# A change to a kernel

A Trainium2 kernel in raw Bass. Each change is traced through the code before it is run; then its result is given, and at the end why.

## The inputs

From the reference program:

~~~python
kernel_name = 'mk_adj_preln_d2_adj_r2_da2dc6'
_drawn_inputs = setup_inputs
def setup_inputs(seed: int=0):
    np.random.seed(seed)
    _w = jnp.asarray
    def _rec_inputs():
        import jax
        import jax.numpy as jnp
        _gk = jax.random.key(seed)
        x = -0.0002037 + 1 * jax.random.normal(jax.random.fold_in(_gk, 1), (5000, 128), jnp.float32)
        _a = jax.random.bernoulli(jax.random.fold_in(_gk, 2), 0.0004, (5000, 5000))
        _a = jnp.logical_or(_a, jnp.swapaxes(_a, -1, -2))
        _a = jnp.logical_or(_a, jnp.eye(5000, dtype=bool))
        _af = _a.astype(jnp.float32)
        adj = _af
        return (x, adj)
    x, adj = _rec_inputs()
    def _L0_gnn_setup():
        import jax, jax.numpy as jnp
        import numpy as np
        N = 5000
        F = 128
        C = 16
        AL = 0.1
        EPS = 1e-12
        key = jax.random.key(seed)
        k1, k2, k3, k4 = jax.random.split(key, 4)
        A = (jax.random.uniform(k1, (N, N)) > 0.99).astype(jnp.float32)
        x = jax.random.normal(k2, (N, F), dtype=jnp.float32)
        h0 = jax.random.normal(k3, (N, F), dtype=jnp.float32)
        labels = jax.random.randint(k4, (N,), 0, C)
        y = jax.nn.one_hot(labels, C, dtype=jnp.float32)
        return {'input': x, 'A': A, 'h0': h0, 'y': y}
    _L0_gnn_all = _L0_gnn_setup()
    _L0_gnn_in = {k: v for k, v in _L0_gnn_all.items() if k in ('h0', 'y')}
    del _L0_gnn_all
    def _L1_gnn_setup():
        import jax, jax.numpy as jnp
        import numpy as np
        N = 5000
        NFEAT = 128
        NHID = 128
        key = jax.random.key(seed)
        k1, k2, k3, k4 = jax.random.split(key, 4)
        x = jax.random.normal(k1, (N, NFEAT), dtype=jnp.float32)
        adj = jax.random.uniform(k2, (N, N), dtype=jnp.float32)
        stdv = 1.0 / np.sqrt(NHID)
        weight = jax.random.uniform(k3, (2 * NFEAT, NHID), dtype=jnp.float32, minval=-stdv, maxval=stdv)
        bias = jax.random.uniform(k4, (NHID,), dtype=jnp.float32, minval=-stdv, maxval=stdv)
        return {'x': x, 'adj': adj, 'weight': weight, 'bias': bias}
    _L1_gnn_all = _L1_gnn_setup()
    _L1_gnn_in = {k: v for k, v in _L1_gnn_all.items() if k in ('weight', 'bias')}
    del _L1_gnn_all
    return {'x': x, 'adj': adj, 'L0_gnn_h0': _L0_gnn_in['h0'], 'L0_gnn_y': _L0_gnn_in['y'], 'L1_gnn_weight': _L1_gnn_in['weight'], 'L1_gnn_bias': _L1_gnn_in['bias']}
def setup_inputs(seed=0):
    import zlib
    import numpy as np
    out = dict(_drawn_inputs(seed))
    spreads = {}
    factors = {'L1_gnn_bias': 3.172}
    for name, (base, spread) in spreads.items():
        noise = np.random.default_rng([zlib.crc32(name.encode()), seed]).standard_normal(out[name].shape)
        drawn = base * np.exp(spread * noise) if base else spread * noise
        out[name] = jnp.asarray(drawn.astype(out[name].dtype))
    for name, factor in factors.items():
        out[name] = (out[name] * factor).astype(out[name].dtype)
    return out
~~~

## The kernel

This version passes the check below. Parts that the changes do not touch are left out, as marked.

~~~python
from contextlib import ExitStack
import concourse.bass as bass
from concourse import mybir
F32 = mybir.dt.float32
F16 = mybir.dt.float16
BF16 = mybir.dt.bfloat16
F8 = mybir.dt.float8e4
U8 = mybir.dt.uint8
U32 = mybir.dt.uint32
I32 = mybir.dt.int32
ALU = mybir.AluOpType
ACT = mybir.ActivationFunctionType
AX = mybir.AxisListType
P = 128
LN_EPS = 1e-5
L1_EPS = 1e-12
ALPHA = 0.1
def binary_path(nc, x, adj, h0, y, weight, bias, out, unfit):
    N, F = x.shape
    C = y.shape[1]
    FULL = N // P
    REST = N - FULL * P
    TILES = FULL + 1
    SIDE = 4
    WIDE = SIDE * P
    STRIPS = TILES // SIDE
    LAST = STRIPS - 1
    CHUNK = 8
    CHUNKS = TILES // CHUNK
    BANKS = 4
    MASKS = 4
    SLOTS = 8
    LAG = 3
    SUM = 2 * F + 1
# ... lines 35 to 40 stand in the diff
    def parts(s):
        return [nodes_of(SIDE * s + a) if isinstance(s, int) else P for a in range(SIDE)]
    def wide(s):
        return sum(parts(s))
    ctx = ExitStack()
    with ctx:
        def sb(name, shape, dt=F32):
            return ctx.enter_context(nc.sbuf_tensor(name, shape, dt))
        def bank(name):
            return ctx.enter_context(nc.psum_tensor(name, [P, WIDE], F32))
        def sem(name):
            return ctx.enter_context(nc.semaphore(name))
        raw = sb("raw", [P, CHUNKS, SIDE, CHUNK * P])
        first = sb("first", [P, TILES, SUM], F16)
        second = sb("second", [P, TILES, 2 * F], F16)
        nodes = sb("nodes", [P, TILES, F])
        kept = sb("kept", [P, TILES, WIDE], F8)
        label_row = sb("label_row", [P, TILES * P], BF16)
        mask = sb("mask", [P, MASKS, WIDE], BF16)
        masked = sb("masked", [P, SLOTS, WIDE], F8)
        sums = sb("sums", [P, SIDE, SUM])
        labels = sb("labels", [P, TILES, C])
# ... lines 63 to 75 stand in the diff
        equal = sb("equal", [P, TILES])
        some_all = sb("some_all", [P, STRIPS, TILES])
# ... lines 78 to 84 stand in the diff
        bad = sb("bad", [P, 4])
        real = sb("real", [P, 1])
        kept_dram = nc.dram_tensor("kept_dram", [STRIPS, P, TILES, WIDE], U8, kind="Internal").ap()
        h0_stage = second[:, :, :].bitcast(F32)
        spare = raw[:, :, :, :].rearrange("p c a f -> p (c a f)")[:, KEPT * TILES * WIDE // 4:]
        own, own_t, support_t, partial, result = (spare[:, k * WIDE:(k + 1) * WIDE] for k in range(5))
        inner, outer = (spare[:, k * WIDE:k * WIDE + STRIPS * TILES] for k in (5, 6))
        kept_slots = raw[:, :, :, :].rearrange("p c a f -> p (c a f)").bitcast(F8)
        def kept_slot(k):
            return kept_slots[:, k * TILES * WIDE:(k + 1) * TILES * WIDE].rearrange("p (t i) -> p t i", i=WIDE)
# ... lines 95 to 117 stand in the diff
        joined = sem("joined")
        turned = sem("turned")
        kept_ready = sem("kept_ready")
        mask_made = sem("mask_made")
        masked_ready = sem("masked_ready")
        summed = sem("summed")
        counted = sem("counted")
        sums_copied = sem("sums_copied")
        norm_ready = sem("norm_ready")
# ... lines 127 to 132 stand in the diff
        supported = sem("supported")
        product = sem("product")
        result_ready = sem("result_ready")
        stored = sem("stored")
        pool_counts = sem("pool_counts")
        product_read = sem("product_read")
        added = sem("added")
        passed = {e: sem(f"passed_{e}") for e in ("sp", "pe", "act", "v", "pool")}
# ... lines 141 to 143 left out
        def by_tile(ap):
            return ap[0:FULL * P, :].rearrange("(t p) f -> p t f", p=P)
# ... lines 146 to 151 left out
        def over_strips2(eng, body, after_first=None):
            body(LAST, 0, 0, SIDE - 1)
            if after_first:
                after_first()
            with eng.Fori(0, LAST // KEPT) as r:
                for k in range(KEPT):
                    body(r * KEPT + k, r * KEPT + (k + 1), r, k)
        def first_of(s):
            return isinstance(s, int) and s == 0
# ... lines 161 to 174 left out
            return ap[:, :, :].rearrange("p s t -> p (s t)")
        def chunk_columns(c):
            return c * CHUNK * P, min(N, (c + 1) * CHUNK * P)
# ... lines 178 to 188 stand in the diff
                    sp.dma_start(raw[:, c, 0:full, 0:hi - lo],
                                 adj[bass.ds(s * WIDE, full * P), lo:hi].rearrange("(a p) f -> p a f", p=P)
                                 ).then_inc(raw_in[c], 16)
                    if full < SIDE:
                        sp.dma_start(raw[0:REST, c, full, 0:hi - lo], adj[FULL * P:N, lo:hi]).then_inc(raw_in[c], 16)
# ... lines 194 to 199 stand in the diff
                sp.dma_start(b_all[:, :], bias.rearrange("(o n) -> o n", o=1).to_broadcast([P, F])
                             ).then_inc(w_loaded, 16)
                def strip(s):
                    for c in range(CHUNKS):
                        sp.wait_ge(turned, s * TILES + (c + 1) * CHUNK)
                        if not isinstance(s, int) or s < LAST:
                            load(s + 1, c)
                            sp.wait_ge(kept_ready, s * TILES + (c + 1) * CHUNK)
                            sp.sem_inc(passed["sp"], 1)
                            sp.dma_start(kept_dram[bass.ds(s, 1), :, c * CHUNK:(c + 1) * CHUNK, :]
                                         .rearrange("s p t i -> p (s t) i"),
                                         kept[:, c * CHUNK:(c + 1) * CHUNK, :].bitcast(U8)).then_inc(spilled[c], 16)
# ... lines 212 to 223 left out
                sp.dma_start(out[FULL * P:N, :], result[0:REST, full * F:SIDE * F]).then_inc(stored, 16)
                def again(r, more):
                    for k in range(KEPT):
                        s = r * KEPT + k
                        sp.wait_ge(result_ready, s + 2)
# ... lines 229 to 233 left out
                    again(r, True)
                again(LAST // KEPT - 1, False)
                sp.wait_ge(stored, 16 * (LAST + 2))
# ... lines 237 to 248 stand in the diff
                    c = j // CHUNK
                    if j % CHUNK == 0:
                        pe.wait_ge(raw_in[c], s * 16 + (16 if not isinstance(s, int) or s < LAST else 32))
                    pe.wait_ge(masked_ready, s * TILES + (j + 1))
                    col = (j % CHUNK) * P
                    for a, n in enumerate(parts(s)):
                        last = nc.tensor.transpose(turn_ps[j % BANKS][0:nodes_of(j), a * P:a * P + n],
                                                   raw[0:n, c, a, col:col + nodes_of(j)], ident[0:n, 0:n])
                    last.then_inc(turned, 1)
                def multiply(s, j):
                    pe.wait_ge(masked_ready, s * TILES + (j + 1 + BANKS))
                    if j % SIDE == 0 and isinstance(s, int) and s == 0:
                        pe.wait_ge(split, j // SIDE + 1)
                    if j == 0 and not (isinstance(s, int) and s == 0):
                        pe.wait_ge(sums_copied, s * SIDE)
                    pe.sem_inc(passed["pe"], 1)
                    for a, n in enumerate(parts(s)):
                        last = nc.tensor.matmul(sum_ps[a][0:n, 0:SUM], masked[:, j % SLOTS, a * P:a * P + n],
                                                first[:, j, :], start=j == 0, stop=j == TILES - 1)
                    last.then_inc(summed, 1)
                for j in range(LAG):
                    turn(0, j)
                def strip(s):
                    for j in range(TILES):
                        if j + LAG < TILES:
                            turn(s, j + LAG)
                        elif not isinstance(s, int) or s < LAST:
# ... lines 276 to 321 stand in the diff
                                         ACT.Copy).then_inc(label_rows, 1)
# ... lines 323 to 332 stand in the diff
                        last = nc.scalar.activation(target[0:rows, tiles, 0:F],
                                                    scaled[0:rows, buffer, lo * F:(lo + n) * F]
                                                    .rearrange("p (a f) -> p a f", f=F), ACT.Copy)
                    last.then_inc(high_ready, 1)
# ... lines 337 to 344 stand in the diff
                    for j in range(TILES):
                        if j % CHUNK == 0:
                            act.wait_ge(counted, s * CHUNKS + (j // CHUNK + 1))
                            if not first_of(s):
                                act.wait_ge(spilled[j // CHUNK], s * 16)
                        act.wait_ge(turned, s * TILES + (j + 1))
                        act.sem_inc(passed["act"], 1)
# ... lines 352 to 355 left out
                        if first_of(s):
                            if j % SIDE == 1 and j // SIDE + 2 < STRIPS:
                                k = j // SIDE + 2
                                rectify(k, k % 2, first, k)
# ... lines 360 to 366 stand in the diff
                            if j == 28:
                                rectify(s + (STRIPS - 1), 0, second, s - 1)
                over_strips(act, strip)
                copy_sums(LAST)
                act.wait_ge(varied, STRIPS + 1)
                nc.scalar.activation(spread[:, 0:SIDE], variance[:, 0:SIDE], ACT.Sqrt, bias=eps[:]).then_inc(rooted, 1)
                rectify(2 * STRIPS - 1, 0, second, LAST)
                def strip2(s, q, r, k):
                    act.wait_ge(own_turned, q + 1)
                    nc.scalar.activation(own_t[:, :], turn_ps[0][:, :], ACT.Copy, scale=1.0 / SCALE).then_inc(operands, 1)
                    act.wait_ge(supported, q + 1)
                    nc.scalar.activation(support_t[:, 0:wide(s)], sum_ps[k][:, 0:wide(s)], ACT.Copy,
                                         scale=1.0 / SCALE).then_inc(operands, 1)
                over_strips2(act, strip2)
            @block.vector
            def _(v):
                done = [0]
                def link(instruction):
                    done[0] += 1
                    instruction.then_inc(vector_steps, 1)
                    v.wait_ge(vector_steps, done[0])
                v.wait_ge(constants, CONSTANTS)
                v.wait_ge(y_loaded, 32)
                link(nc.vector.tensor_scalar(hot[:, :, :], labels[:, :, :], 1.0, None, ALU.is_equal))
                weighted = scaled[:, :, :].rearrange("p a f -> p (a f)")[:, 0:TILES * C].rearrange("p (t c) -> p t c", c=C)
                link(nc.vector.tensor_tensor(weighted, hot[:, :, :],
# ... lines 393 to 443 stand in the diff
                    step = [0]
                    def link(instruction):
                        step[0] += 1
                        instruction.then_inc(vector_steps, 1)
                        v.wait_ge(vector_steps, (s - 1) * LINKS + (before + step[0]))
                    for j in range(TILES):
                        if j % CHUNK == 0:
                            v.wait_ge(counted, s * CHUNKS + (j // CHUNK + 1))
                        v.wait_ge(kept_ready, s * TILES + (j + 1))
                        v.wait_ge(summed, s * TILES + (j + 1))
# ... lines 454 to 458 left out
                        else:
                            v.sem_inc(passed["v"], 1)
                        r = nodes_of(j)
                        nc.vector.scalar_tensor_tensor(
# ... lines 463 to 483 stand in the diff
                            last = f(*piece)
                        return last
                    def cols(ap, rows, lo, n):
# ... lines 487 to 489 left out
                    v.wait_ge(product, q * 2 + 1)
                    each(lambda rows, tiles, lo, n: nc.vector.tensor_tensor(
                        cols(partial, rows, lo, n), cols(turn_ps[1], rows, lo, n),
                        b_all[0:rows, :].unsqueeze(1).to_broadcast([rows, n, F]), ALU.add)).then_inc(added, 1)
                    v.wait_ge(added, q * 3 + 1)
                    v.wait_ge(product, q * 2 + 2)
# ... lines 496 to 530 left out
            def _(pool):
                constant = [0]
                def known(instruction):
                    constant[0] += 1
                    instruction.then_inc(constants, 1)
# ... lines 536 to 558 stand in the diff
                def link(instruction):
                    done[0] += 1
                    instruction.then_inc(pool_steps, 1)
# ... lines 562 to 575 stand in the diff
                    pool.wait_ge(high_ready, index + 1)
                    pool.sem_inc(passed["pool"], 1)
                    for rows, tiles, lo, n in pieces(s, target is second):
                        last = nc.gpsimd.tensor_tensor(target[0:rows, tiles, F:2 * F],
                                                       buffered(buffer)[0:rows, lo:lo + n, :],
                                                       target[0:rows, tiles, 0:F], ALU.subtract)
                    last.then_inc(split, 1)
# ... lines 583 to 596 stand in the diff
                    cols = slice(c * CHUNK, (c + 1) * CHUNK)
                    nc.gpsimd.tensor_copy(some_all[:, s, cols], some[:, cols]).then_inc(pool_counts, 1)
                    nc.gpsimd.tensor_copy(equal_all[:, s, cols], equal[:, cols]).then_inc(pool_counts, 1)
                    pool.wait_ge(pool_counts, s * (2 * CHUNKS) + 2 * (c + 1))
                    pool.sem_inc(counted, 1)
                def linker(s):
                    step = [0]
# ... lines 604 to 610 stand in the diff
                    pool.wait_ge(norm_ready, s + 1)
                    pool.sem_inc(passed["pool"], 1)
                    tiles = bass.ds(s * SIDE, SIDE)
                    link(nc.gpsimd.tensor_tensor(buffered(1), sums[:, :, 0:F], sums[:, :, F:2 * F], ALU.add))
                    link(nc.gpsimd.tensor_tensor(buffered(1), buffered(1),
                                                 norm[:, :].unsqueeze(2).to_broadcast([P, SIDE, F]), ALU.mult))
                    nc.gpsimd.tensor_tensor(nodes[:, tiles, :], nodes[:, tiles, :], buffered(1),
                                            ALU.add).then_inc(x1_ready, 1)
                def moments_to_variance(s, link):
                    pool.wait_ge(moments, s + 1)
                    pool.sem_inc(passed["pool"], 1)
# ... lines 622 to 660 stand in the diff
                    tiles = bass.ds(s * SIDE, SIDE)
                    nc.gpsimd.tensor_tensor(own.rearrange("p (a f) -> p a f", f=F), second[:, tiles, 0:F], second[:, tiles, F:2 * F],
                                            ALU.add).then_inc(own_joined, 1)
                over_strips2(pool, strip2)
def general_path(nc, x, adj, h0, y, weight, bias, out, guard):
    N, F = x.shape
    C = y.shape[1]
    FULL = N // P
    REST = N - FULL * P
    TILES = FULL + 1
    GROUP = 4
    GROUPS = TILES // GROUP
    SLOTS = 2
# ... lines 674 to 676 left out
    with ctx:
        def sb(name, shape):
            return ctx.enter_context(nc.sbuf_tensor("g_" + name, shape, F32))
        def bank(name):
            return ctx.enter_context(nc.psum_tensor("g_" + name, [P, GROUP * P], F32))
        def sem(name):
            return ctx.enter_context(nc.semaphore("g_" + name))
        raw = sb("raw", [P, N])
        nodes = sb("nodes", [P, TILES, F])
        start = sb("start", [P, TILES, F])
        hidden = sb("hidden", [P, TILES, F])
        labels = sb("labels", [P, TILES, C])
# ... lines 689 to 692 left out
        stats = sb("stats", [P, TILES, 6])
        mean = sb("mean", [P, TILES])
        variance = sb("variance", [P, TILES])
        apart = sb("apart", [P, TILES])
        spread = sb("spread", [P, TILES])
        inverse = sb("inverse", [P, TILES])
        l1_norm = sb("l1_norm", [P, 1])
        l1_inverse = sb("l1_inverse", [P, 1])
        scaled = sb("scaled", [P, F])
        own = sb("own", [P, F])
        own_t = sb("own_t", [F, P])
        support_t = sb("support_t", [F, P])
        w = sb("w", [F, 2, F])
        b_row = sb("b_row", [1, F])
        ones = sb("ones", [P, P])
        ident = sb("ident", [P, P])
        eps = sb("eps", [P, 1])
        adj_ps = [bank(f"adj_ps{i}") for i in range(SLOTS)]
        mask_ps = [bank(f"mask_ps{i}") for i in range(SLOTS)]
        sum_ps = bank("sum_ps")
# ... lines 713 to 715 left out
        constants = sem("constants")
        loaded = sem("loaded")
        raw_loaded = sem("raw_loaded")
        label_turned = sem("label_turned")
# ... lines 720 to 722 left out
        summed = sem("summed")
# ... lines 724 to 730 left out
        product = sem("product")
# ... lines 732 to 738 left out
        def by_tile(ap):
            return ap[0:FULL * P, :].rearrange("(t p) f -> p t f", p=P)
        with nc.Block() as block:
            @block.gpsimd
            def _(pool):
                with guard(pool):
# ... lines 745 to 749 left out
                    nc.gpsimd.affine_select(out=ident[:], in_=ones[:], compare_op=ALU.is_equal, fill=0.0,
                                            base=0, pattern=[[-1, P]], channel_multiplier=1).then_inc(constants, 1)
# ... lines 752 to 769 left out
            def _(pe):
                with guard(pe):
                    pe.wait_ge(constants, 5)
                    pe.wait_ge(loaded, 16 * LOADS)
                    for g in range(GROUPS):
                        if g >= SLOTS:
                            pe.wait_ge(label_copied, g - SLOTS + 1)
                        for b in range(GROUP):
                            k = g * GROUP + b
                            last = nc.tensor.transpose(adj_ps[g % SLOTS][0:C, b * P:b * P + rows(k)],
# ... lines 780 to 848 left out
                            def link(instruction):
                                step[0] += 1
                                instruction.then_inc(vector_steps, 1)
                                v.wait_ge(vector_steps, t * per_tile[0] + (before + step[0]))
# ... lines 853 to 855 left out
                            def link(instruction):
                                step[0] += 1
                                instruction.then_inc(vector_steps, 1)
                                v.wait_ge(vector_steps, before + step[0])
# ... lines 860 to 867 left out
                        def link(instruction):
                            done[0] += 1
                            instruction.then_inc(vector_steps, 1)
                            v.wait_ge(vector_steps, done[0])
# ... lines 872 to 978 left out
~~~

## The check

Each version is built for the chip and then run in the instruction-level simulator with its race detector on. The run must end, and the outputs must be finite and agree with the reference within bounds. A version can fail by a data race, a semaphore race, a deadlock, NaN or inf, wrong values, a read of memory that it has not written, or a refusal by the build. The simulator fills memory that was never written with NaN and refuses most reads of bytes that still belong to an earlier tile.

## Change 1, to the kernel above

~~~diff
--- before.py
+++ after.py
@@ -35,6 +35,8 @@
     SCALE = 4096.0
     OTHER = 2.0 ** -12
     ROUND = 1.5 * 2.0 ** 23
+    X_PIECES = 4
+    PIECE = TILES // X_PIECES
     KEPT = 3
     def nodes_of(t):
         return P if t < FULL else REST
@@ -63,13 +65,14 @@
         hot = sb("hot", [P, TILES, C])
         classes = sb("classes", [P, C])
         label = sb("label", [P, TILES])
-        diagonal = sb("diagonal", [P, 2, WIDE], BF16)
+        label_t = sb("label_t", [TILES, P], BF16)
         stats = sb("stats", [P, TILES, 6])
         mean = sb("mean", [P, TILES])
         variance = sb("variance", [P, TILES])
         apart = sb("apart", [P, TILES])
         spread = sb("spread", [P, TILES])
-        inverse = sb("inverse", [P, TILES])
+        gain = sb("gain", [P, TILES])
+        offset = sb("offset", [P, TILES])
         scaled = sb("scaled", [P, 2, WIDE])
         norm = sb("norm", [P, SIDE])
         some = sb("some", [P, TILES])
@@ -78,7 +81,8 @@
         equal_all = sb("equal_all", [P, STRIPS, TILES])
         ident = sb("ident", [P, P])
         ones = sb("ones", [P, P])
-        ones16 = sb("ones16", [P, P], BF16)
+        tenth = sb("tenth", [P, 1])
+        ident16 = sb("ident16", [TILES, TILES], BF16)
         w = sb("w", [F, 2, F])
         b_all = sb("b_all", [P, F])
         eps = sb("eps", [P, 1])
@@ -95,23 +99,23 @@
         turn_ps = [bank(f"turn_ps{i}") for i in range(BANKS)]
         sum_ps = [bank(f"sum_ps{i}") for i in range(SIDE)]
         constants = sem("constants")
-        CONSTANTS = 15
+        CONSTANTS = 16
         y_loaded = sem("y_loaded")
-        x_loaded = sem("x_loaded")
+        x_loaded = [sem(f"x_loaded{k}") for k in range(X_PIECES)]
         h0_loaded = sem("h0_loaded")
         w_loaded = sem("w_loaded")
         raw_in = [sem(f"raw_in{c}") for c in range(CHUNKS)]
         spilled = [sem(f"spilled{c}") for c in range(CHUNKS)]
         kept_in = [sem(f"kept_in{k}") for k in range(KEPT)]
         labelled = sem("labelled")
-        diagonals = sem("diagonals")
+        label_turned = sem("label_turned")
+        label_turn_copied = sem("label_turn_copied")
         spread_out = sem("spread_out")
         label_rows = sem("label_rows")
         moments = sem("moments")
         varied = sem("varied")
         rooted = sem("rooted")
         inverted = sem("inverted")
-        centred = sem("centred")
         rectified = sem("rectified")
         high_ready = sem("high_ready")
         split = sem("split")
@@ -127,6 +131,7 @@
         x1_ready = sem("x1_ready")
         vector_steps = sem("vector_steps")
         pool_steps = sem("pool_steps")
+        support_cleared = sem("support_cleared")
         own_joined = sem("own_joined")
         own_turned = sem("own_turned")
         operands = sem("operands")
@@ -178,11 +183,14 @@
         with nc.Block() as block:
             @block.sync
             def _(sp):
-                sp.wait_ge(constants, CONSTANTS)
                 sp.dma_start(labels[:, 0:FULL, :], by_tile(y)).then_inc(y_loaded, 16)
+                for k in range(X_PIECES):
+                    lo, hi = k * PIECE, min(FULL, (k + 1) * PIECE)
+                    sp.dma_start(nodes[:, lo:hi, :], x[lo * P:hi * P, :].rearrange("(t p) f -> p t f", p=P)
+                                 ).then_inc(x_loaded[k], 16)
+                sp.wait_ge(constants, 2)
                 sp.dma_start(labels[0:REST, FULL, :], y[FULL * P:N, :]).then_inc(y_loaded, 16)
-                sp.dma_start(nodes[:, 0:FULL, :], by_tile(x)).then_inc(x_loaded, 16)
-                sp.dma_start(nodes[0:REST, FULL, :], x[FULL * P:N, :]).then_inc(x_loaded, 16)
+                sp.dma_start(nodes[0:REST, FULL, :], x[FULL * P:N, :]).then_inc(x_loaded[X_PIECES - 1], 16)
                 def load(s, c):
                     lo, hi = chunk_columns(c)
                     full = sum(n == P for n in parts(s))
@@ -194,6 +202,7 @@
                 for c in range(CHUNKS):
                     load(0, c)
                 hs = h0_stage.rearrange("p t f -> p (t f)").rearrange("p (t f) -> p t f", f=F)
+                sp.wait_ge(constants, CONSTANTS)
                 sp.dma_start(hs[:, 0:FULL, :], by_tile(h0)).then_inc(h0_loaded, 16)
                 sp.dma_start(hs[0:REST, FULL, :], h0[FULL * P:N, :]).then_inc(h0_loaded, 16)
                 sp.dma_start(w[:, :, :], weight.rearrange("(k p) n -> p k n", p=F)).then_inc(w_loaded, 16)
@@ -237,12 +246,18 @@
             @block.tensor
             def _(pe):
                 pe.wait_ge(constants, CONSTANTS)
+                pe.wait_ge(labelled, 1)
+                nc.tensor.transpose(turn_ps[0][0:TILES, 0:P], label[:, :], ident[:, :]).then_inc(label_turned, 1)
+                pe.wait_ge(label_turn_copied, 1)
                 for g in range(STRIPS):
-                    pe.wait_ge(diagonals, g + 1)
                     if g >= SIDE:
                         pe.wait_ge(label_rows, g - SIDE + 1)
-                    nc.tensor.matmul(sum_ps[g % SIDE][:, :], ones16[:, :], diagonal[:, g % 2, :],
-                                     start=True, stop=True).then_inc(spread_out, 1)
+                    for a in range(SIDE):
+                        t = g * SIDE + a
+                        last = nc.tensor.matmul(sum_ps[g % SIDE][:, a * P:(a + 1) * P],
+                                                ident16[:, t:t + 1].to_broadcast([TILES, P]), label_t[:, :],
+                                                start=True, stop=True)
+                    last.then_inc(spread_out, 1)
                 pe.wait_ge(label_rows, STRIPS)
                 pe.sem_inc(summed, SLOTS)
                 def turn(s, j):
@@ -276,46 +291,62 @@
                             turn(s + 1, j + LAG - TILES)
                         multiply(s, j)
                 over_strips(pe, strip, LAST - 1)
-                def strip2(s, q, r, source, support_ps):
+                def turn_own(q):
                     pe.wait_ge(own_joined, q + 1)
+                    pe.sem_inc(passed["pe"], 1)
                     for a in range(SIDE):
                         last = nc.tensor.transpose(turn_ps[0][:, a * P:(a + 1) * P], own[:, a * P:(a + 1) * P], ident[:, :])
                     last.then_inc(own_turned, 1)
+                def multiply_own(q):
+                    pe.wait_ge(operands, q * 2 + 1)
                     if not first_of(q):
-                        pe.wait_ge(kept_in[source], r * 16 + 16)
-                    src = kept if first_of(q) else kept_slot(source)
+                        pe.wait_ge(product_read, q)
                     pe.sem_inc(passed["pe"], 1)
+                    for a in range(SIDE):
+                        last = nc.tensor.matmul(turn_ps[1][:, a * F:(a + 1) * F], own_t[:, a * P:(a + 1) * P],
+                                                w[:, 0, :], start=True, stop=True)
+                    last.then_inc(product, 1)
+                def finish(q):
+                    pe.wait_ge(operands, q * 2 + 2)
+                    pe.sem_inc(passed["pe"], 1)
+                    for a in range(SIDE):
+                        last = nc.tensor.matmul(turn_ps[2][:, a * F:(a + 1) * F], support_t[:, a * P:(a + 1) * P],
+                                                w[:, 1, :], start=True, stop=True)
+                    last.then_inc(product, 1)
+                def strip2(s, q, r, k):
+                    if not first_of(q):
+                        pe.wait_ge(kept_in[k], r * 16 + 16)
+                        pe.sem_inc(passed["pe"], 1)
+                    src = kept if first_of(q) else kept_slot(k)
                     for j in range(TILES):
                         if first_of(q) and j % SIDE == 0:
                             pe.wait_ge(split, STRIPS + j // SIDE + 1)
                         for part in range(2):
-                            last = nc.tensor.matmul(support_ps[:, 0:wide(s)], second[:, j, part * F:(part + 1) * F],
+                            last = nc.tensor.matmul(sum_ps[k][:, 0:wide(s)], second[:, j, part * F:(part + 1) * F],
                                                     src[:, j, 0:wide(s)],
                                                     start=j == 0 and part == 0, stop=j == TILES - 1 and part == 1)
-                        if j == CHUNK:
-                            pe.wait_ge(operands, q * 2 + 1)
-                            if not first_of(q):
-                                pe.wait_ge(product_read, q)
-                            for a, n in enumerate(parts(s)):
-                                own_product = nc.tensor.matmul(turn_ps[1][0:n, a * F:(a + 1) * F],
-                                                               own_t[:, a * P:a * P + n], w[:, 0, :],
-                                                               start=True, stop=True)
-                            own_product.then_inc(product, 1)
-                            pe.sem_inc(passed["pe"], 1)
+                        if not first_of(q):
+                            if j == SIDE:
+                                finish(q - 1)
+                            if j == CHUNK:
+                                turn_own(q)
+                            if j == 2 * CHUNK:
+                                multiply_own(q)
                     last.then_inc(supported, 1)
-                    pe.wait_ge(operands, q * 2 + 2)
-                    for a, n in enumerate(parts(s)):
-                        last = nc.tensor.matmul(turn_ps[2][0:n, a * F:(a + 1) * F], support_t[:, a * P:a * P + n],
-                                                w[:, 1, :], start=True, stop=True)
-                    last.then_inc(product, 1)
+                    if first_of(q):
+                        turn_own(q)
+                        multiply_own(q)
                 pe.wait_ge(w_loaded, 32)
-                over_strips2(pe, lambda s, q, r, k: strip2(s, q, r, k, sum_ps[k]))
+                over_strips2(pe, strip2)
+                finish(STRIPS - 1)
                 pe.wait_ge(bad_ready, 1)
                 nc.tensor.matmul(turn_ps[3][0:1, 0:1], bad[:, 3:4], ones[:, 0:1],
                                  start=True, stop=True).then_inc(bad_summed, 1)
             @block.scalar
             def _(act):
                 act.wait_ge(constants, CONSTANTS)
+                act.wait_ge(label_turned, 1)
+                nc.scalar.activation(label_t[:, :], turn_ps[0][0:TILES, 0:P], ACT.Copy).then_inc(label_turn_copied, 1)
                 for g in range(STRIPS):
                     act.wait_ge(spread_out, g + 1)
                     nc.scalar.activation(label_row[:, g * WIDE:(g + 1) * WIDE], sum_ps[g % SIDE][:, :],
@@ -323,10 +354,19 @@
                 act.wait_ge(varied, 1)
                 nc.scalar.activation(spread[:, :], variance[:, :], ACT.Sqrt, bias=eps[:]).then_inc(rooted, 1)
                 def rectify(index, buffer, target, s):
-                    act.wait_ge(centred, index + 1)
+                    if target is first:
+                        act.wait_ge(inverted, 1)
+                        if index >= 2:
+                            act.wait_ge(split, index - 1)
+                    else:
+                        act.wait_ge(inverted, s + 2)
+                        act.wait_ge(split, index)
                     act.sem_inc(passed["act"], 1)
-                    nc.scalar.activation(scaled[:, buffer, :], scaled[:, buffer, :], ACT.Relu,
-                                         scale=SCALE).then_inc(rectified, 1)
+                    for a in range(SIDE):
+                        k = s * SIDE + a if target is first else a
+                        last = nc.scalar.activation(scaled[:, buffer, a * F:(a + 1) * F], nodes[:, s * SIDE + a, :],
+                                                    ACT.Relu, bias=offset[:, k:k + 1], scale=gain[:, k:k + 1])
+                    last.then_inc(rectified, 1)
                     act.wait_ge(rectified, index + 1)
                     act.sem_inc(passed["act"], 1)
                     for rows, tiles, lo, n in pieces(s, target is second):
@@ -337,8 +377,9 @@
                 def copy_sums(s):
                     act.wait_ge(summed, (s + 1) * TILES + SLOTS)
                     act.wait_ge(x1_ready, s + 1)
-                    for a in range(0, 2):
-                        nc.scalar.activation(sums[:, a, :], sum_ps[a][:, 0:SUM], ACT.Copy).then_inc(sums_copied, 1)
+                    act.sem_inc(passed["act"], 1)
+                    for a, n in enumerate(parts(s)):
+                        nc.scalar.activation(sums[0:n, a, :], sum_ps[a][0:n, 0:SUM], ACT.Copy).then_inc(sums_copied, 1)
                 rectify(0, 0, first, 0)
                 rectify(1, 1, first, 1)
                 def strip(s):
@@ -360,7 +401,7 @@
                         else:
                             if j == 2:
                                 copy_sums(s - 1)
-                            if j == 16:
+                            if j == 22:
                                 act.wait_ge(varied, s + 1)
                                 nc.scalar.activation(spread[:, 0:SIDE], variance[:, 0:SIDE], ACT.Sqrt,
                                                      bias=eps[:]).then_inc(rooted, 1)
@@ -393,51 +434,40 @@
                                              classes[:, :].unsqueeze(1).to_broadcast([P, TILES, C]), ALU.mult))
                 nc.vector.reduce_sum(label[:, :], weighted, AX.X).then_inc(labelled, 1)
                 v.wait_ge(labelled, 1)
-                v.wait_ge(x_loaded, 32)
-                for t in range(TILES):
-                    last = nc.vector.bn_stats(stats[:, t, :], nodes[:, t, :])
+                v.sem_inc(masked_ready, BANKS)
+                for k in range(X_PIECES):
+                    v.wait_ge(x_loaded[k], 32 if k == X_PIECES - 1 else 16)
+                    for t in range(k * PIECE, (k + 1) * PIECE):
+                        last = nc.vector.bn_stats(stats[:, t, :], nodes[:, t, :])
                 link(last)
                 combine(nc.vector, link, TILES)
                 nc.vector.tensor_scalar(variance[:, :], variance[:, :], 1.0 / F, None, ALU.mult).then_inc(varied, 1)
+                def invert(link, k):
+                    link(nc.vector.reciprocal(gain[:, 0:k], spread[:, 0:k]))
+                    link(nc.vector.tensor_scalar(gain[:, 0:k], gain[:, 0:k], SCALE, None, ALU.mult))
+                    nc.vector.scalar_tensor_tensor(out=offset[:, 0:k], in0=mean[:, 0:k], scalar=-1.0, in1=gain[:, 0:k],
+                                                   op0=ALU.mult, op1=ALU.mult).then_inc(inverted, 1)
                 v.wait_ge(rooted, 1)
-                link(nc.vector.reciprocal(inverse[:, :], spread[:, :]))
-                def centre(k):
-                    if k >= 2:
-                        v.wait_ge(split, k - 1)
-                    for a in range(SIDE):
-                        t = k * SIDE + a
-                        last = nc.vector.tensor_scalar(scaled[:, k % 2, a * F:(a + 1) * F], nodes[:, t, :],
-                                                       mean[:, t:t + 1], inverse[:, t:t + 1],
-                                                       ALU.subtract, ALU.mult)
-                    last.then_inc(centred, 1)
-                centre(0)
-                centre(1)
-                v.sem_inc(masked_ready, BANKS)
+                invert(link, TILES)
                 before = done[0]
-                LINKS = 2
+                LINKS = 3
                 def make_mask(s, j):
                     nc.vector.tensor_scalar(mask[:, j % MASKS, :], label_row[:, bass.ds(s * WIDE, WIDE)],
                                             label[:, j:j + 1], OTHER, ALU.is_equal, ALU.max).then_inc(mask_made, 1)
-                def copy_sums(s, link):
-                    v.wait_ge(summed, (s + 1) * TILES + SLOTS)
-                    v.wait_ge(x1_ready, s + 1)
-                    for a in range(2, SIDE):
-                        n = parts(s)[a]
-                        nc.vector.tensor_copy(sums[0:n, a, :], sum_ps[a][0:n, 0:SUM]).then_inc(sums_copied, 1)
+                def norms(s, link):
                     v.wait_ge(sums_copied, (s + 1) * SIDE)
-                    link(nc.vector.tensor_scalar(norm[:, :], sums[:, :, SUM - 1], L1_EPS, None, ALU.max))
-                    link(nc.vector.reciprocal(norm[:, :], norm[:, :]))
-                    nc.vector.tensor_scalar(norm[:, :], norm[:, :], (1.0 - ALPHA) / SCALE, None,
-                                            ALU.mult).then_inc(norm_ready, 1)
+                    link(nc.vector.tensor_scalar(norm[:, :], sums[:, :, SUM - 1], L1_EPS, SCALE / (1.0 - ALPHA),
+                                                 ALU.max, ALU.mult))
+                    nc.vector.reciprocal(norm[:, :], norm[:, :]).then_inc(norm_ready, 1)
                 def moments_of(s):
                     v.wait_ge(x1_ready, s + 2)
                     v.sem_inc(passed["v"], 1)
                     for a in range(SIDE):
                         last = nc.vector.bn_stats(stats[:, a, :], nodes[:, s * SIDE + a, :])
                     last.then_inc(moments, 1)
-                def invert(s):
+                def reinvert(s, link):
                     v.wait_ge(rooted, s + 2)
-                    nc.vector.reciprocal(inverse[:, 0:SIDE], spread[:, 0:SIDE]).then_inc(inverted, 1)
+                    invert(link, SIDE)
                 v.wait_ge(label_rows, STRIPS)
                 make_mask(0, 0)
                 def strip(s):
@@ -463,21 +493,18 @@
                             out=masked[0:r, j % SLOTS, 0:wide(s)], in0=turn_ps[j % BANKS][0:r, 0:wide(s)],
                             scalar=1.0, in1=mask[0:r, j % MASKS, 0:wide(s)], op0=ALU.is_equal, op1=ALU.mult,
                             accum_out=equal[0:r, j:j + 1], saturate=False).then_inc(masked_ready, 1)
-                        if first_of(s):
-                            if j % SIDE == 1 and j // SIDE + 2 < STRIPS:
-                                centre(j // SIDE + 2)
-                        else:
-                            if j == 2:
-                                copy_sums(s - 1, link)
-                            if j == 12:
+                        if not first_of(s):
+                            if j == 5:
+                                norms(s - 1, link)
+                            if j == 14:
                                 moments_of(s - 1)
-                            if j == 20:
-                                invert(s - 1)
+                            if j == 25:
+                                reinvert(s - 1, link)
                 over_strips(v, strip)
                 done[0] = before + LINKS * LAST
-                copy_sums(LAST, link)
+                norms(LAST, link)
                 moments_of(LAST)
-                invert(LAST)
+                reinvert(LAST, link)
                 def strip2(s, q, r, k):
                     def each(f):
                         for piece in pieces(s, True):
@@ -536,23 +563,24 @@
                 def then(instruction):
                     known(instruction)
                     pool.wait_ge(constants, constant[0])
+                known(nc.gpsimd.memset(labels[:, FULL, :], 0.0))
                 known(nc.gpsimd.memset(nodes[:, FULL, :], 0.0))
-                known(nc.gpsimd.memset(second[:, FULL, :], 0.0))
-                known(nc.gpsimd.memset(labels[:, FULL, :], 0.0))
-                known(nc.gpsimd.memset(kept[:, FULL, :], 0.0))
+                known(nc.gpsimd.iota(classes[:, :], pattern=[[1, C]], base=0, channel_multiplier=0,
+                                     allow_small_or_imprecise_dtypes=True))
+                known(nc.gpsimd.memset(eps[:, :], LN_EPS))
+                then(nc.gpsimd.memset(ones[:, :], 1.0))
+                then(nc.gpsimd.affine_select(out=ident[:, :], in_=ones[:, :], compare_op=ALU.is_equal, fill=0.0,
+                                             base=0, pattern=[[-1, P]], channel_multiplier=1))
+                known(nc.gpsimd.tensor_copy(ident16[:, :], ident[0:TILES, 0:TILES]))
+                known(nc.gpsimd.memset(tenth[:, :], ALPHA))
                 known(nc.gpsimd.memset(some[:, :], 0.0))
                 known(nc.gpsimd.memset(equal[:, :], 0.0))
-                known(nc.gpsimd.memset(eps[:, :], LN_EPS))
-                known(nc.gpsimd.memset(ones16[:, :], 1.0))
-                known(nc.gpsimd.iota(classes[:, :], pattern=[[1, C]], base=0, channel_multiplier=0,
-                                     allow_small_or_imprecise_dtypes=True))
+                known(nc.gpsimd.memset(kept[:, FULL, :], 0.0))
+                known(nc.gpsimd.memset(second[:, FULL, :], 0.0))
                 then(nc.gpsimd.memset(real[:, :], 0.0))
                 known(nc.gpsimd.memset(real[0:REST, :], 1.0))
                 then(nc.gpsimd.memset(first[:, 0:FULL, SUM - 1], 1.0))
                 known(nc.gpsimd.tensor_copy(first[:, FULL, SUM - 1:SUM], real[:, :]))
-                then(nc.gpsimd.memset(ones[:, :], 1.0))
-                known(nc.gpsimd.affine_select(out=ident[:, :], in_=ones[:, :], compare_op=ALU.is_equal, fill=0.0,
-                                              base=0, pattern=[[-1, P]], channel_multiplier=1))
                 assert constant[0] == CONSTANTS
                 pool.wait_ge(constants, CONSTANTS)
                 done = [0]
@@ -562,14 +590,7 @@
                     pool.wait_ge(pool_steps, done[0])
                 pool.sem_inc(counted, CHUNKS)
                 pool.sem_inc(x1_ready, 1)
-                pool.wait_ge(labelled, 1)
-                for g in range(STRIPS):
-                    if g >= 2:
-                        pool.wait_ge(spread_out, g - 1)
-                    nc.gpsimd.tensor_tensor(diagonal[:, g % 2, :].rearrange("p (a q) -> p a q", q=P),
-                                            ident[:, :].unsqueeze(1).to_broadcast([P, SIDE, P]),
-                                            label[:, g * SIDE:(g + 1) * SIDE].unsqueeze(2).to_broadcast([P, SIDE, P]),
-                                            ALU.mult).then_inc(diagonals, 1)
+                stage = h0_stage.rearrange("p t f -> p (t f)").rearrange("p (t f) -> p t f", f=F)
                 def buffered(buffer):
                     return scaled[:, buffer, :].rearrange("p (a f) -> p a f", f=F)
                 def split_low(index, buffer, target, s):
@@ -583,14 +604,14 @@
                 for k in range(STRIPS):
                     split_low(k, k % 2, first, k)
                 pool.wait_ge(h0_loaded, 32)
-                stage = h0_stage.rearrange("p t f -> p (t f)").rearrange("p (t f) -> p t f", f=F)
-                for k in range(STRIPS):
-                    tiles = slice(k * SIDE, (k + 1) * SIDE)
-                    link(nc.gpsimd.tensor_scalar(stage[:, tiles, :], stage[:, tiles, :], ALPHA, None, ALU.mult))
-                    link(nc.gpsimd.tensor_tensor(nodes[:, tiles, :], nodes[:, tiles, :], stage[:, tiles, :], ALU.add))
-                link(nc.gpsimd.memset(second[:, FULL, :], 0.0))
                 before = done[0]
-                LINKS = 10
+                STARTED = 2
+                LINKS = 11
+                def add_start(s, link):
+                    tiles = bass.ds(s * SIDE, SIDE)
+                    link(nc.gpsimd.tensor_tensor(buffered(1), stage[:, tiles, :],
+                                                 tenth[:, :].unsqueeze(1).to_broadcast([P, SIDE, F]), ALU.mult))
+                    link(nc.gpsimd.tensor_tensor(nodes[:, tiles, :], nodes[:, tiles, :], buffered(1), ALU.add))
                 def put_counts(s, c):
                     pool.wait_ge(masked_ready, s * TILES + ((c + 1) * CHUNK + BANKS))
                     pool.sem_inc(passed["pool"], 1)
@@ -604,7 +625,10 @@
                     def link(instruction):
                         step[0] += 1
                         instruction.then_inc(pool_steps, 1)
-                        pool.wait_ge(pool_steps, s * LINKS + (before + step[0]))
+                        if first_of(s):
+                            pool.wait_ge(pool_steps, before + step[0])
+                        else:
+                            pool.wait_ge(pool_steps, (s - 1) * LINKS + (before + STARTED + step[0]))
                         pool.sem_inc(passed["pool"], 1)
                     return link
                 def residual(s, link):
@@ -622,39 +646,31 @@
                     combine(nc.gpsimd, link, SIDE)
                     nc.gpsimd.tensor_scalar(variance[:, 0:SIDE], variance[:, 0:SIDE], 1.0 / F, None,
                                             ALU.mult).then_inc(varied, 1)
-                def centre(s, link):
-                    pool.wait_ge(inverted, s + 1)
-                    pool.wait_ge(x1_ready, s + 2)
-                    pool.sem_inc(passed["pool"], 1)
-                    link(nc.gpsimd.tensor_tensor(buffered(0), nodes[:, bass.ds(s * SIDE, SIDE), :],
-                                                 mean[:, 0:SIDE].unsqueeze(2).to_broadcast([P, SIDE, F]), ALU.subtract))
-                    nc.gpsimd.tensor_tensor(buffered(0), buffered(0),
-                                            inverse[:, 0:SIDE].unsqueeze(2).to_broadcast([P, SIDE, F]),
-                                            ALU.mult).then_inc(centred, 1)
                 def strip(s):
-                    if first_of(s):
-                        for c in range(CHUNKS):
-                            put_counts(s, c)
-                        return
-                    link = linker(s - 1)
-                    residual(s - 1, link)
+                    link = linker(s)
                     put_counts(s, 0)
-                    moments_to_variance(s - 1, link)
+                    if not first_of(s):
+                        residual(s - 1, link)
                     put_counts(s, 1)
-                    centre(s - 1, link)
+                    if not first_of(s):
+                        moments_to_variance(s - 1, link)
                     put_counts(s, 2)
-                    split_low(s + (STRIPS - 1), 0, second, s - 1)
+                    add_start(s, link)
                     put_counts(s, 3)
+                    if not first_of(s):
+                        split_low(s + (STRIPS - 1), 0, second, s - 1)
                     put_counts(s, 4)
                 over_strips(pool, strip)
-                link = linker(LAST)
+                link = linker(STRIPS)
                 residual(LAST, link)
                 moments_to_variance(LAST, link)
-                centre(LAST, link)
                 split_low(2 * STRIPS - 1, 0, second, LAST)
                 def strip2(s, q, r, k):
                     if first_of(q):
                         pool.wait_ge(split, 2 * STRIPS)
+                        pool.sem_inc(passed["pool"], 1)
+                        nc.gpsimd.memset(support_t[:, wide(LAST):WIDE], 0.0).then_inc(support_cleared, 1)
+                        pool.wait_ge(support_cleared, 1)
                     else:
                         pool.wait_ge(own_turned, q)
                     pool.sem_inc(passed["pool"], 1)
~~~

### Trace

1. The diff in order.
 - Constants: `X_PIECES = 4`, `PIECE = 10`.
 - Buffers: `diagonal`, `inverse` and `ones16` go. `label_t` [40,128] BF16, `gain`, `offset`, `tenth` and `ident16` [40,40] BF16 arrive.
 - Semaphores: `x_loaded` becomes four, `CONSTANTS` 16. `label_turned`, `label_turn_copied` and `support_cleared` are new; `diagonals` and `centred` go.
 - Sync: y and x loads move before any constants wait, then `constants >= 2`, later `CONSTANTS`.
 - Tensor: label transpose plus 4 matmuls per g; the second pass is split into `turn_own`, `multiply_own`, `finish`.
 - Scalar: label copy, `rectify` reading `nodes` with gain and offset, `copy_sums` for all four sides, root at j=22.
 - Vector: pieces, `invert`, `norms`, `reinvert`, `LINKS = 3`.
 - Pool: constants reordered, `add_start` per strip, `LINKS = 11`, `support_t` memset.

2. Constants on pool. The calls are labels, nodes, classes, eps, ones (then), ident (then), ident16, tenth, some, equal, kept, second, real (then), real rows, first (then), first FULL: 16, matching. Does `constants >= 2` on sync mean labels and nodes tails? Pool instructions 3 to 5 are issued before the first `then` at count 5. The Trainium skill's GPSIMD page says completion needs all eight cores, and each core takes the instructions in order, so instruction n+1 cannot complete before n. Labels and nodes are the first two, so 2 means both. The DMA into rows 0:REST of tile FULL follows both memsets. The early x loads write tiles 0..38 and the labels load tiles 0..38; the memsets touch only tile 39. Closed.

3. x pieces. k=0: 0..10, k=3: 30..39 plus the tail, so `x_loaded[3]` reaches 32. Vector waits 16, 16, 16, 32, each a full count. Scalar reads `nodes` in `rectify` after `inverted >= 1`, which follows vector's reads. Pool's `add_start` reads and writes `nodes` from strip 0 at c=3, in order after `split_low(9)`, which waits `high_ready >= 10`, after scalar read the last node tiles. The write after read is ordered.

4. Label row. `labelled` rises after `label`; tensor transposes [128,40] fp32 into `turn_ps[0][0:40,0:128]`. The label of a missing row is a reduction of zeros times classes, finite. Labels 0..15 are exact in BF16. Matmul g,a: lhsT is `ident16[:, t:t+1]` broadcast to [40,128], so out[m,i] = label_t[t,i]: the row of tile t in every partition. Four matmuls with `start=True` at disjoint columns of one bank: each clears bits, not data, and nothing accumulates (PSUM page). A stationary step of 0 is inside the range that page gives for weight loads. t tops at 39. `label_t` is written before the wait `label_turn_copied >= 1`. Does `turn(0,0)` into `turn_ps[0]` follow the scalar read? Yes, `label_rows` waits follow on tensor. `ident16` copies after ident's `then`. Closed.

5. Rectify first. gain = SCALE/std, offset = -mean·gain; Relu(gain·x+offset) equals SCALE·relu((x-mean)/std). `invert(link, TILES)` links the two gain ops before the third. `scaled[:, buffer]` reuse: index 2 waits `split >= 1`, so pool has read buffer 0. Vector's `weighted` in `scaled` was read before `labelled` was waited, and `inverted` follows. `s` is static there. For second, `a` selects gain and nodes from runtime `s - 1`, as `bass.ds`-style index `s * SIDE + a` on the tile dimension; the old vector code indexed `nodes[:, s * SIDE + a, :]` with dynamic s in `moments_of`.

6. Rectify second: index = s+9 with s ≥ 1, argument s-1; waits `inverted >= s+1` and `split >= s+9`. For s=1: inverted 2 is the initial one plus `reinvert(0)`; split 10 is all of first. For s=9's index 18: inverted 10, split 18: the nine-indexed run gives 10+8 = 18. LAST: index 19, inverted 11, split 19. Counts close. Are nodes final? `reinvert` follows rooted, varied, moments, `x1_ready`, residual. Scalar writes `scaled[:,0]`; pool temporaries use `buffered(1)`. `gain[:,0:4]` rewriting at strip s+1 j=25 waits `rooted >= s+3`, issued by scalar at j=22, before its `rectify` at j=28 of that strip but after the previous rectify. The previous rectify's completion: scalar waited `rectified`. Good; rooted then covers it transitively.

7. Does `second` get written before `stage` is read? `stage` is `second` bitcast. Both hold 512 bytes per tile: 256 F16 against 128 F32, so stage tile t occupies second tile t exactly. Strip s: `add_start(s)` uses tiles 4s..4s+3, and scalar's `rectify(.., s-1)` writes tiles 4s-4..4s-1, whose stage was read in strip s-1. Scalar's write waits `inverted`, after `moments`, after `x1_ready >= s+1`, which pool issued in residual of strip s after `add_start(s-1)`'s link. Ordered. Tile 39: stage rows REST.. are zero by memset before the h0 DMA (sync waits 16). Is second tile 39 left zero there? Both pieces write only [0:REST] for tile FULL if `pieces` does so; rows from REST keep the memset zero, since h0 writes only rows 0:REST and the removed memset only restored zeros. REST = 8. Stage in rows 0:8 is replaced by the rectify. Closed. `nodes` tail rows stay finite.

8. Pool step counts. Strip 0: `add_start` two links, steps before+1, before+2, STARTED 2. A middle strip: residual 2, `combine` c, add_start 2, so 4+c = 11 needs c = 7. Old: LINKS 10 = residual 2 + c + centre 1, c = 7. Agrees. For s=1: (0)·11+before+2+step. `linker(STRIPS)`: s=10, (9)·11+before+2 after strips 1..9 gave 99. Agrees. Vector: `norms` 1, `reinvert` 2, LINKS 3. In strip 1 base `before`; the tail `done[0] = before + 27`. Agrees. `before` is taken after invert's two links.

9. Residual. `norm` = 1/(max(d,eps)·SCALE/0.9) = 0.9/(SCALE·d), as before. `norms` at j=5 waits `sums_copied >= 4s`; scalar's `copy_sums` at j=2 waits `summed` and `x1_ready >= s`. Tensor's next-strip j=0 multiply waits `sums_copied >= 4s`. Do vector's masks keep going while blocked at j=5? `masked` SLOTS 8 and the tensor lag: `multiply(s,0)` waits `masked_ready >= 40s+5`, i.e. masks 0 only, already satisfied. Scalar at j=2 needs `summed` of the last strip; that needs masked up to previous 39, done, and tensor issues turn(s,3)-like work needing `masked_ready >= 40s+j+1`. multiply(s-1,39) preceded by turn(s,2), which needs masked of about item 40s-2. No cycle. Then turned(s,3..5) for vector j=5..: turn(s,3) needs sums_copied? It precedes multiply(s,0). Vector at j=5 mask already needed kept_ready(s,5), which scalar gives after copy_sums at j=2; fine.

10. `x1_ready` order: pool put_counts(s,0) now precedes residual(s-1). It waits masked_ready 40s+8+4, masks 0..7. Vector must pass j=5 `norms`, which needs scalar's `copy_sums(s-1)`, which needs `x1_ready >= s`, given in strip s-1. No cycle. Vector `moments_of` at j=14 waits `x1_ready >= s+1` from residual after put_counts 0. Then put_counts(s,1) needs masks to 15; vector passed j=14. moments_to_variance is then done; scalar at j=22 waits varied, pool reached it after chunk 1. `counted` waits: vector at j=24 needs `counted` s·5+4, which with the initial 5 means chunk 3 of strip s-1. Vector j=25 waits rooted, scalar j=22. Scalar j=28 needs inverted, given at vector j=25. Pool put_counts(s,3) before split_low; no cycle. Strip counts are one strip behind, so of the counts that strip s+1 waits for, pool's split_low(high_ready from scalar j=28) blocks that of chunk 4 only. Good.

11. `buffered(1)` in strip 0: `add_start(0)` overwrites it after split_low(9) read buffer 1 on pool. Do those reads finish? `split_low` index 9's last instruction is on pool; `add_start` has no semaphore wait on `split >= 10`. The prior code's residual used the same buffer after links. Which wait covers it? put_counts(0,3) comes after, put_counts(0,0..2) before: these wait `pool_counts`, incremented by later pool instructions, and completion on pool is in order per core as in step 2. For later strips the last read of buffer 1 is the linked or `x1_ready` add in residual; its increment is `x1_ready`, and `moments_to_variance` waits `moments >= s+1`, which vector gives after `x1_ready`. So add_start follows. Closed.

12. `sums` reads. `copy_sums` writes sums[0:n,...] for n of parts(s). For LAST, side 3 writes rows 0:8, the rest keeping strip 8's finite values. Scalar overwriting `sums` waits `x1_ready >= s+1`; vector's `norms` read precedes through norm_ready. Before, vector wrote two sides; the release is the same. The tail: `norm` for LAST reads finite values. nodes[8:128, 39] get finite junk.

13. Junk in tail rows: does nodes' junk reach `own`? `own` is from second, whose tail rows are zero. Now `turn_own` and `multiply_own` run full 128 columns: own_t all finite, `turn_ps[1]` fully written. `finish` reads `support_t` all 512 columns: the first q=0 is LAST, wide = 392; columns 392..512 are memset by pool. `support_t` lies in `spare` in `raw`. Is raw free then? Pool waited `split >= 20`, after rectify(19), after summed for all strips, so turned. Who orders the memset before `finish(0)`? It runs on tensor at q=1, j=4, after `operands >= 2`; scalar waited `own_turned >= 1`, tensor waited `own_joined >= 1`, pool issued own after `support_cleared`. Ordered. Scalar's write covers 0:392, disjoint. Kept_slot loads by sync into raw lie below spare by KEPT.

14. Second pass pipeline. q=0: 40 tiles into sum_ps[3] (k=SIDE-1), supported, turn_own(0), multiply_own(0). Scalar strip2(q=0): own_turned 1, operands 1, supported 1, operands 2. Fine. q=1: j=4 finish(0) → product 2; product order is 1 own, 2 finish. j=8 turn_own(1) waits own_joined 2: pool waits `own_turned >= 1`. j=16 multiply_own(1): operands >= 3, scalar after own_turned 2; `product_read >= 1` by vector after product 1 or 2. finish(0) precedes, so no deadlock. turn_ps[0] overwrite at turn_own(1): scalar read of it was operands 1, waited in multiply_own(0). own_t rewrite by scalar after own_turned 2 while multiply_own(0) read it: tensor completes matmuls in order, so own_turned 2 implies it. turn_ps[2] at finish(1), q=2 j=4: vector's read of finish(0) — `product_read` q: multiply_own(1) waits product_read >= 1. If product_read is raised after reading both halves, finish(1) follows. Its lines are left out; the old code had the same wait before its second product, so the same guard applies. support_t rewrite for q=1 by scalar waits `supported >= 2`, after finish(0) in tensor order. sum_ps[k]: q=1,2,3 use k 0,1,2; q=4 reuses k=0 long after operands(q=1) was waited at finish(1). sum_ps[3] is only q=0, and before it pass one's reads: q=0's wait on split ≥ 11 at j=0 only, while `sum_ps[3]` for LAST was copied by scalar; does tensor start after that copy? Tile 0 waits `split >= 11`, met early in strip 1. Writes to sum_ps[3] begin at once after pass one's last matmul, while scalar's `copy_sums(LAST)` still reads sum_ps[3].

15. What orders that? j=36 waits split ≥ 20, which follows the copy; j=0..32 wait only split ≤ 19. Split 19 is strip LAST's split of tiles 32..35, issued by rectify at scalar j=28 of strip LAST, before `copy_sums(LAST)`. In the old code `source` and bank for q=0 were also 3, `sum_ps[k]`, and the copy of side 3 was on vector. There `own_joined >= 1` stood first in strip2: pool's strip2 waits `split >= 2 * STRIPS` before own, so tensor waited for split 20, i.e. after the copies. The new strip2 moves `turn_own` to the end for q=0, so that wait is gone from the front.

16. Another guard? `w_loaded >= 32` was met long ago. `over_strips2` passes no after_first shown for tensor. `passed["pe"]` only increments. So after multiply(LAST,39), tensor issues matmul `sum_ps[3][:, 0:392]` with start=True, while scalar waits `summed >= 408`, then reads `sum_ps[0]`, [1], [2], [3]. The read of sum_ps[3][0:8, 0:257] is unordered with the overwriting: same partitions and bank. The order j=0 onward needs only `split` 11..19. Nothing closes it. `kept` has the last strip's data by multiply's dependencies, at best through masked_ready and left-out lines.

17. Forecast: the counts, `stage`/`second` overlap, and step totals close; the open one is tensor's first second-pass matmul into `sum_ps[3]` against scalar's `copy_sums(LAST)` read, lost with the leading `own_joined` wait. It is met on every schedule as an unordered pair, and the detector should report it before any wrong value is compared.

Verdict before the run: it fails with a data race (chance of passing: 10 in 100).

### Result

The version failed with a data race.

~~~text
PsumBankConflict: PSUM bank conflict (core 0): Activation READ(sum_ps3) and the earlier PE WRITE(sum_ps3) both use PSUM bank 7, partitions 0-31, and nothing orders them: the earlier instruction is PE instruction #3248 and engine Activation is only synchronized with PE instructions through #3241.
Prior Instruction I-2244 :  PE Matmult out=[dt.float32@sum_ps3_set:[[512, 128], [1, 392]]] in=[dt.float8e4@kept_set+1536:[[20480, 128], [1, 392]], dt.float16@second_set+768:[[10240, 128], [1, 128]]] start_tensor_calc=False stop_tensor_calc=False tile_size=(128, 128) tile_position=(0, 0) 
Current Instruction I-3394 : ACT Activation out=[dt.float32@sums_set+771:[[1028, 8], [1, 257]]] in=[dt.float32@sum_ps3_set:[[512, 8], [1, 257]], 0, 1, 0] func=ActivationFunctionType.Copy  update:S[sums_copied]++1
~~~

## Trying a fix

Steps 14 to 16 found this fault. Activation I-3394 is side 3 of `copy_sums(LAST)`; PE I-2244 is the second pass writing `sum_ps3`, bank 7. A repair must make tensor wait for all `STRIPS * SIDE` = 40 sum copies before `over_strips2`.

~~~diff
--- before.py
+++ after.py
@@ -338,4 +338,6 @@
                         multiply_own(q)
                 pe.wait_ge(w_loaded, 32)
+                pe.wait_ge(sums_copied, STRIPS * SIDE)
+                pe.sem_inc(passed["pe"], 1)
                 over_strips2(pe, strip2)
                 finish(STRIPS - 1)
~~~

Scalar raises `sums_copied` four times in each of ten strips, so 40 means that the last bank read is complete. That copy needs `summed` 408 and `x1_ready` 10, both reachable without the second pass, so no cycle appears. The early `turn_own` stays deferred. The remaining risk is a fault in the second pass that the conflict hid, in `finish`, `support_t` or the left-out `product_read` lines. Chance of passing: 83 in 100.

The patched version passed the check.

The pass confirms that waiting for `sums_copied` 40 cures the fault; the patched version was not run on a chip. It gives up the overlap of the q=0 matmuls with `copy_sums(LAST)`. The cause's "must make tensor wait" is too strong: a bank without pending readers at q=0 would also do, as would a leading `own_joined` wait, which asks for more. The added `passed["pe"]` increment was not tested alone.

## Why change 1 failed

The Trainium skill's PSUM page gives the rule: a TensorE write and a ScalarE read in one bank and quadrant at once collide, with status 1004 and wrong data. Before the change, the leading `own_joined` wait protected the copy. The hazard is real on a chip: besides the collision, `start=True` can overwrite sums not yet copied (not run).

The trace in hindsight. The forecast was right about the bank and the read; it named the first second-pass matmul, and the message names the one at j=3 of the same group. Steps 14 to 16 decided it: the lost leading `own_joined` wait.

Step 6 is false: "gain[:,0:4] rewriting at strip s+1 j=25 waits rooted >= s+3". That strip calls `reinvert(s, link)`, which waits for s+2.

Step 14 is false: "met early in strip 1". `split` 11 comes from `split_low(10)`, after `put_counts(1, 3)` and scalar's `rectify` at j=28, so late in strip 1.

Step 4 misplaces a source: the PSUM page gives no range for the stationary step. The range is on the Trainium skill's TensorE page, as a constraint of Fast Weight Load.

Step 14's `product_read` guard and step 7's "if `pieces` does so" rested on left-out lines. The pass of the patched version, which keeps those parts, leaves no checker objection to them.

To carry over. When a leading wait moves behind other work in a software-pipelined pass, check what else it ordered, above all the first write to a PSUM bank whose last pass-one result another engine still copies out.
